# A change to a kernel

A Trainium2 kernel in raw Bass for eight cores. Each change is traced through the code before it is run; then its result is given, and at the end why.

## The inputs

From the reference program:

~~~python
kernel_name = 'mk_cond_seq_d1_seqx_r2_6d04ed'
~~~

The reference program's inputs, by name, type and shape, before any split over the cores:

~~~text
x: float32 [16, 512, 512]
cond_1024: float32 [16, 512]
L0_cond_ln1_w: float32 [512]
L0_cond_ln1_b: float32 [512]
L0_cond_ln2_w: float32 [512]
L0_cond_ln2_b: float32 [512]
L0_cond_wq: float32 [512, 512]
L0_cond_bq: float32 [512]
L0_cond_wk: float32 [512, 512]
L0_cond_bk: float32 [512]
L0_cond_wv: float32 [512, 512]
L0_cond_bv: float32 [512]
L0_cond_wo: float32 [512, 512]
L0_cond_bo: float32 [512]
L0_cond_wt_attn: float32 [512, 1024]
L0_cond_bt_attn: float32 [1024]
L0_cond_wt_ffn: float32 [512, 1024]
L0_cond_bt_ffn: float32 [1024]
L0_cond_w1: float32 [512, 2048]
L0_cond_b1: float32 [2048]
L0_cond_w2: float32 [2048, 512]
L0_cond_b2: float32 [512]
~~~

## The kernel

This version passes the check below. Parts that the changes do not touch are left out, as marked.

~~~python
from contextlib import ExitStack
import concourse.bass as bass
from concourse import mybir
ALU = mybir.AluOpType
ACT = mybir.ActivationFunctionType
AX = mybir.AxisListType
F32 = mybir.dt.float32
F32R = mybir.dt.float32r
P = 128
HI, LO = 0, 1
PASSES = [(HI, HI), (HI, LO), (LO, HI)]
Q_LO, Q_HI, K_HI, K_LO = range(4)
STACK_PARTS = [slice(Q_HI, K_HI + 1), slice(Q_LO, K_HI + 1, 2), slice(Q_HI, K_LO + 1, 2)]
EPS = 1e-5
DMA = 16
VECS = ("ln1_w", "ln1_b", "ln2_w", "ln2_b", "bq", "bk", "bv", "bt_attn", "bt_ffn", "b1")
def r(ap):
    return ap.bitcast(F32R)
def wait(eng, sem, value):
    if value > 0:
        eng.wait_ge(sem, value)
def conditioned_layer(nc, x, condT_in, vecs, wq, wk, wv, wo, bo, wt_attn, wt_ffn, w1, w2, b2, out):
    NB, T, D = x.shape
    KF = w1.shape[0]
    HD = 32
    NH = D // HD
    TT = T // P
    KD = D // P
    HG = P // HD
    NG = NH // HG
    RING = 8
    SUB = 4
    VW = 2 * HD + 1
    HALF = D // 2
    SCALE = float(HD) ** -0.5
    assert TT == SUB and KD == SUB and NG == SUB and NH == 16 and T == 512 and D == 512 and NB == 2
# ... lines 37 to 50 left out
    def sb(name, shape):
        n = 4
        for s in shape[1:]:
            n *= s
        return at(name, shape, take(n))
    ident = sb("ident", [P, P])
    vec = sb("vec", [P, n_vec])
    condT = sb("condT", [P, KD, NB])
    one_plus = sb("one_plus", [P, 2, KD, NB])
    shift_part = sb("shift_part", [P, 2, 2, KD, NB])
    mod = sb("mod", [P, 2, 2, KD, NB])
    minus_half = sb("minus_half", [P, TT])
    stats = sb("stats", [P, TT, 6])
    mean_var = sb("mean_var", [P, TT, 2])
    neg_mean = sb("neg_mean", [P, TT])
    var_eps = sb("var_eps", [P, TT])
    rstd = sb("rstd", [P, TT])
    xz = sb("xz", [P, TT, D])
    xt = sb("xt", [P, T])
    xnT_place = take(2 * KD * T * 4)
    xnT = at("xnT", [P, 2, KD, T], xnT_place)
    staging = sb("staging", [P, 4, T])
    bo_b = sb("bo_b", [P, D])
    b2_b = sb("b2_b", [P, D])
    w_o = sb("w_o", [P, 2, KD, D])
# ... lines 76 to 85 left out
    TILE = T * 4
    p_place, pf_place, halves_place, attnT_place = take(8 * TILE), take(4 * TILE), take(4 * TILE), take(8 * TILE)
    p_hi = at("p_hi", [P, 4, T], p_place)
    p_lo = at("p_lo", [P, 4, T], p_place + 4 * TILE)
    p_full = at("p_full", [P, 4, T], pf_place)
    u_place = take(2 * TILE)
    u_sb = at("u_sb", [VW, 2, T], u_place)
    rows = at("rows", [P, 2, T], u_place)
    ROW = 96
    halves = at("halves", [P, 2, 2, T], halves_place)
    third_halves = at("third_halves", [P, 2, T], qkv_place + (FRING - 1) * 2 * D * 4)
    attnT = at("attnT", [P, 2, NG, T], attnT_place)
    wt_raw = [[at(f"wt_raw_attn{h}", [P, KD, D], p_place + h * 4 * TILE) for h in range(2)],
              [at(f"wt_raw_ffn{h}", [P, KD, D], xnT_place + h * 4 * TILE) for h in range(2)]]
    w_raw = {"k": at("w_raw_k", [P, 2, KD, HALF], pf_place), "q": at("w_raw_q", [P, 2, KD, HALF], halves_place),
             "v": at("w_raw_v", [P, 2, KD, HALF], p_place), "o": at("w_raw_o", [P, 2, KD, HALF], p_place + 4 * TILE)}
# ... lines 102 to 108 stand in the diff
    f_mod = at("f_mod", [P, KD, T], stack_place)
    v_op = sb("v_op", [P, TT, NH, VW])
    res = [xz, halves[:].rearrange("p g c t -> p (g c) t")]
    zrows = staging
    lnT, fnT = [attnT, xnT], [xnT, attnT]
    hid, hid_full = p_hi, p_full
    with ExitStack() as whole:
        def sem(name):
            return whole.enter_context(nc.semaphore(name))
        ps = [whole.enter_context(nc.psum_tensor(f"ps{i}", [P, 512], F32)) for i in range(8)]
        ST, S, G, TR, U = ps[0:2], ps[2:4], ps[4:6], ps[6], ps[7]
        ACC, HB, TB = ps[0:4], ps[4:6], ps[6:8]
        vec_landed, cond_landed, bias_landed = sem("vec_landed"), sem("cond_landed"), sem("bias_landed")
        wt_landed = [[[sem(f"wt_landed{i}_{h}_{k}") for k in range(0, KD, 2)] for h in range(2)] for i in range(2)]
        w_landed = {(n, h): sem(f"w_landed_{n}{h}") for n in "kqvo" for h in range(2)}
        x0_landed = [sem(f"x0_landed{i}") for i in range(2)]
        ident_zero, ident_done, half_done, ones_done = sem("ident_zero"), sem("ident_done"), sem("half_done"), sem("ones_done")
        t_ready, t_copied, t_turned = sem("t_ready"), sem("t_copied"), sem("t_turned")
        mod_step, mod_done = sem("mod_step"), sem("mod_done")
        w_hi_done, w_lo_done = sem("w_hi_done"), sem("w_lo_done")
        x_landed, stats_done, mv_done = sem("x_landed"), sem("stats_done"), sem("mv_done")
        moments_done, rstd_done, z_done = sem("moments_done"), sem("rstd_done"), sem("z_done")
        x_turned, xt_copied, xn_hi, xn_lo = sem("x_turned"), sem("xt_copied"), sem("xn_hi"), sem("xn_lo")
        qk_ready, qk_hi, qk_lo = sem("qk_ready"), sem("qk_hi"), sem("qk_lo")
        stack_landed = [sem(f"stack_landed{i}") for i in range(RING)]
        v_ready, v_hi, v_lo = sem("v_ready"), sem("v_hi"), sem("v_lo")
        o_ready = sem("o_ready")
        s_ready, max_done = sem("s_ready"), sem("max_done")
        neg_turned, neg_copied = sem("neg_turned"), sem("neg_copied")
        neg_landed = [sem(f"neg_landed{i}") for i in range(2)]
        st_ready, exp_done, av_done = sem("st_ready"), sem("exp_done"), sem("av_done")
        split_dve, split_pool = sem("split_dve"), sem("split_pool")
# ... lines 141 to 147 stand in the diff
        frstd_done, fz_done, f_turned = sem("frstd_done"), sem("fz_done"), sem("f_turned")
        ft_copied, fn_hi, fn_lo, b2_added = sem("ft_copied"), sem("fn_hi"), sem("fn_lo"), sem("b2_added")
        fw_landed = [sem(f"fw_landed{i}") for i in range(RAW)]
        fw_hi_first, fw_lo_first, fw_hi, fw_lo = sem("fw_hi_first"), sem("fw_lo_first"), sem("fw_hi"), sem("fw_lo")
        h_ready, gelu_done, hid_hi, hid_lo = sem("h_ready"), sem("gelu_done"), sem("hid_hi"), sem("hid_lo")
        down_done, acc_ready, acc_read, out_stored = sem("down_done"), sem("acc_ready"), sem("acc_read"), sem("out_stored")
        W_PIECES = [("k", 0), ("q", 0), ("v", 0), ("k", 1), ("q", 1), ("v", 1), ("o", 0), ("o", 1)]
        W_SPLIT_AT = {36: ("v", 0), 41: ("k", 1), 45: ("q", 1), 47: ("v", 1), 48: ("o", 0), 49: ("o", 1)}
        def whole_slot(t):
            return [SUB * t + s for s in range(SUB)]
# ... lines 158 to 168 left out
                return SPREAD[i]
            return FIRST.get((kind, n), slots) if b == -1 else slots
        def evacuated_at(b, i):
            kind, rel, n, _ = UNITS[i]
            if b == -1 and n == 1 and kind in "kq":
                return 54 + (kind == "q")
            if (kind, rel, n) == ("k", 1, 1):
                return 53
            if (kind, rel, n) == ("k", 0, 3) and b:
                return 18
# ... lines 179 to 185 stand in the diff
        STACK_AT = {-1: {45: [(1, 0)], 47: [(1, 1)], 48: [(1, 2)], 49: [(1, 3)],
                         56: [(1, 4)], 60: [(1, 5)], 61: [(1, 6)], 62: [(1, 7)]},
                    0: STACK_LATE | {12: [(0, 8)], 13: [(0, 9)], 14: [(0, 10)], 16: [(0, 11)],
                                     26: [(0, 12)], 27: [(0, 13)], 29: [(0, 14)], 32: [(0, 15)]},
                    1: {0: [(0, 7)], 10: [(0, 8)], 11: [(0, 9)], 13: [(0, 10)], 16: [(0, 11)],
                        26: [(0, 12)], 27: [(0, 13)], 29: [(0, 14)], 32: [(0, 15)]}}
        WARM_UP = 15
        STEPS = NB * KF
        FIRST_PIECES = 2 * AHEAD
        FW_LOAD_AT = {40: 0, 41: 1, 42: 2, 43: 3, 53: 4, 60: 5, 61: 6}
        FW_SPLIT_AT = {52: 0, 57: 2, 58: 1, 60: 3, 62: 4}
        FIRST_ORDER = [0, 2, 1, 3, 4, 5]
# ... lines 198 to 204 stand in the diff
        TURN_STEP = {10 + f: f for f in range(KD)}
        DONE_STEP = {KF + 1: 0, STEPS: 1}
        CONDITION_AT = {slot: (1 - i // KD, i % KD) for i, slot in enumerate((49, 51, 52, 54, 55, 57, 58, 60))}
        T_COPY_AT, T_TURN_AT, MODULATION_AT = {55: 1, 61: 0}, {62: 1, 63: 0}, 63
# ... lines 209 to 215 stand in the diff
        UNMAXED = NH * NB - 4
        def halves_for(bb, g):
            return third_halves if (bb, g) == (NB - 1, 2) else halves[:, g % 2]
        def f_bank(f):
            return TR if f % 2 == 0 else G[1]
        def u_bank(head):
            return S[0] if head >= UNMAXED and head % 2 == 0 else U
        def splits_on_pool(n):
            return n % SUB in POOL_KT[n // 64]
        def tile_split(eng, n):
# ... lines 226 to 232 left out
        def bank_freed(b, i):
            freed = {"k": qk_lo, "q": qk_lo, "v": v_lo, "o": res_done}
            j, back = i - 2, 0
            while True:
                if j < 0:
                    j, back = j + len(UNITS), back + 1
                kind, rel, n, _ = UNITS[j]
                if b - back < -1:
                    return freed[kind], 0
                if not 0 <= b - back + rel < NB:
                    j -= 2
# ... lines 244 to 250 stand in the diff
                    j, back = j + len(TURNS), back + 1
                _, kind, rel, n = TURNS[j]
                if b - back < -1:
                    return freed[kind], 0
                if not 0 <= b - back + rel < NB or kind == "f" and f_bank(n) is not TR:
                    j -= 1
                    continue
                return freed[kind], (8 if kind == "neg" else KD) * (b - back + rel) + n + 1
        def passes(one_pass):
            for b in range(-1, NB):
# ... lines 261 to 279 left out
        def out_projection(pe, bank, n, part):
            for m in range(4 * part, 4 * part + 4):
# ... lines 282 to 294 left out
        with nc.Block() as block:
            @block.tensor
            def _(pe):
# ... lines 298 to 310 left out
                def project(b, i, part):
                    kind, rel, n, subs = UNITS[i]
                    bank, bb = G[i % 2], b + rel
                    if part == 0:
# ... lines 315 to 318 left out
                    if kind in "qk":
                        if kind == "k" and n == 0:
                            wait(pe, xn_lo, KD * bb + part + 1)
                        for j, (a, c) in enumerate(PASSES):
                            last = pe.matmul(bank[:], r(w_at[kind][:, a, part, n * P:(n + 1) * P]),
                                             r(lnT[bb][:, c, part, :]), start=(part == 0 and j == 0),
                                             stop=(part == KD - 1 and j == 2))
                        if part == KD - 1:
                            last.then_inc(qk_ready, 1)
                    elif kind == "v":
                        half, tile = n // 2, 2 * (n % 2) + part // 2
                        o = bank[:, (part // 2) * HALF:(part // 2 + 1) * HALF]
                        for k in (2 * (part % 2), 2 * (part % 2) + 1):
# ... lines 332 to 335 left out
                        if part == 3:
                            last.then_inc(v_ready, 1)
                    else:
                        if n == 0 and part == 0:
                            wait(pe, attn_lo, NG * (bb + 1))
                        last = out_projection(pe, bank, n, part)
                        if part == 2:
                            last.then_inc(o_ready, 1)
                def attend(b, live, tau):
                    rel, h, kt = lagging(tau, 3)
                    if rel in live:
# ... lines 347 to 361 left out
                def up(i, parts=range(KD)):
                    b, c = i // KF, i % KF
                    if parts[0] == 0:
                        wait(pe, gelu_done, i - 1)
                        if i == 0:
                            wait(pe, res_done, TT)
                        if i == 1:
                            wait(pe, ft_copied, KD)
                        fw_split(pe, 2 * i)
                    for k in parts:
                        if c == 0:
                            wait(pe, fn_lo, KD * b + k + 1)
                        for j, (a, d) in enumerate(PASSES):
                            last = pe.matmul(HB[i % 2][:], r(w1_ring[:, i % FRING, a, k, :]), r(fnT[b][:, d, k, :]),
# ... lines 376 to 384 stand in the diff
                            n = 64 * b + tau
                            wait(pe, exp_done, n - 1)
                            if s == 0 and t % 2 == 0:
                                wait(pe, neg_landed[t // 2 % 2], DMA * (4 * b + t // 4 + 1))
                            pe.matmul(ST[tau % 2][:], r(stack[0:97, 1, t % RING, s * P:(s + 1) * P]),
                                      r(stack[0:97, 0, t % RING, :]), start=True, stop=True).then_inc(st_ready, 1)
                        rel, h = (t + 4) // NH, (t + 4) % NH
                        if rel in live:
                            m = 64 * (b + rel) + SUB * h + s
                            wait(pe, max_done, m - 1)
# ... lines 395 to 398 left out
                        if s == 2:
                            attend(b, live, tau)
                        for i, (_, rel, _, _) in enumerate(UNITS):
                            for part, slot in enumerate(unit_slots(b, i)):
                                if slot == tau and rel in live:
                                    project(b, i, part)
                        for i, (when, kind, rel, n) in enumerate(TURNS):
                            if when != tau or rel not in live or (kind == "x" and b == -1):
                                continue
                            if kind == "neg":
                                wait(pe, max_done, 64 * (b + rel) + 8 * n + 8)
# ... lines 410 to 415 stand in the diff
                                wait(pe, rows_done, TT * (b + rel + 1))
                                bank = f_bank(n) if kind == "f" else TR
                                if bank is TR:
                                    wait(pe, *turn_bank_freed(b, i))
                                else:
                                    wait(pe, res_done, TT)
                                    wait(pe, ft_copied, n - 1)
                                for q in range(TT):
                                    last = pe.transpose(bank[:, q * P:(q + 1) * P], rows_of[:, q, n * P:(n + 1) * P], ident[:])
# ... lines 425 to 430 left out
                        if s != 2:
                            attend(b, live, tau)
# ... lines 433 to 468 left out
                    if c < KF - 1:
                        last.then_inc(down_done, 1)
                for i in range(STEPS + 1):
                    if i == 0:
                        attend(NB, {-1}, 0)
                        attend(NB, {-1}, 1)
                    if UP_AT[63][0] < i + 1 < STEPS:
                        up(i + 1)
                    if i == 1:
# ... lines 478 to 483 stand in the diff
                            pe.wait_ge(attn_lo, NG * NB)
                            pe.wait_ge(ft_copied, KD)
                        wait(pe, res_done, TT + n - 1)
                        for part in range(3):
                            last = out_projection(pe, TB[n % 2], n, part)
                        last.then_inc(o_ready, 1)
                    if i in TURN_STEP:
                        f = TURN_STEP[i]
                        wait(pe, fz_done, TT * NB)
                        wait(pe, ft_copied, KD + f - 1)
# ... lines 494 to 499 left out
            def _(act):
# ... lines 501 to 504 left out
                def round_fw(j):
# ... lines 506 to 511 left out
                    if j == 2 * (FRING - 1):
                        wait(act, attn_lo, NG + 3)
# ... lines 514 to 519 left out
                def evacuate(b, i):
                    kind, rel, n, _ = UNITS[i]
                    bank, bb = G[i % 2], b + rel
                    if kind in "qk":
                        wait(act, qk_ready, unit_index(kind, bb, n) + 1)
                        if kind == "k":
                            for j in range(HG):
                                wait(act, stack_landed[(n + 1) % 2 * HG + j], 3 * DMA * (2 * bb + (n + 1) // 2))
                        part, bias = (K_HI, col["bk"]) if kind == "k" else (Q_HI, col["bq"])
                        act.activation(r(staging[:, part, :]), bank[:], ACT.Identity,
                                       bias=vec[:, bias + n:bias + n + 1]).then_inc(qk_hi, 1)
                    elif kind == "v":
# ... lines 532 to 534 left out
                        act.activation(r(v_op[:, k:k + 2, h:h + 8, 0:HD]),
# ... lines 536 to 541 left out
                def attention_hi(bb, g):
                    wait(act, normed, NG * bb + g + 1)
# ... lines 544 to 547 left out
                    act.activation(r(attnT[:, HI, g, :]), halves_for(bb, g)[:, 0, :], ACT.Identity,
                                   bias=vec[:, col["bv"] + g:col["bv"] + g + 1]).then_inc(attn_hi, 1)
                def modulate_second(b, f, bank):
                    wait(act, f_turned, KD * b + f + 1)
                    wait(act, st_ready, 64 * NB - 16)
                    act.activation(f_mod[:, f, :], bank[:], ACT.Identity, bias=mod[:, 1, 1, f, b:b + 1],
                                   scale=mod[:, 1, 0, f, b:b + 1]).then_inc(ft_copied, 1)
                def one_pass(b, live):
                    if b == 0:
                        act.wait_ge(w_lo_done, len(W_PIECES))
                    for tau in range(64):
                        t, s = tau // SUB, tau % SUB
                        for when, kind, rel, n in TURNS:
                            if when + 1 != tau or rel not in live:
                                continue
                            bb = b + rel
                            if kind == "neg":
                                wait(act, neg_turned, 8 * bb + n + 1)
                                wait(act, neg_landed[n % 2], DMA * (4 * bb + n // 2))
                                act.activation(r(rows[ROW:ROW + 2 * TT, 0, n % 2 * P:(n % 2 + 1) * P]), TR[0:2 * TT, 0:P], ACT.Copy).then_inc(neg_copied, 1)
                            elif kind == "x" and b >= 0:
                                wait(act, x_turned, KD * bb + n + 1)
                                wait(act, xn_lo, KD * bb + n)
                                act.activation(xt[:], TR[:], ACT.Identity, bias=mod[:, 0, 1, n, bb:bb + 1],
                                               scale=mod[:, 0, 0, n, bb:bb + 1]).then_inc(xt_copied, 1)
                        for when, kind, rel, f in TURNS:
                            if kind == "f" and when + F_LAG == tau and rel in live:
# ... lines 575 to 577 left out
                        if 0 in live:
# ... lines 579 to 582 left out
                        if s == 2:
                            rel, h = (0, t - 1) if t >= 1 else (-1, NH - 1)
                            if rel in live:
                                copy_u(b + rel, h)
                        if 0 in live:
# ... lines 588 to 593 left out
                        for i, (kind, rel, _, _) in enumerate(UNITS):
                            if evacuated_at(b, i) == tau and rel in live and kind != "o":
# ... lines 596 to 599 left out
                def modulate_first(f):
# ... lines 601 to 603 left out
                    act.activation((xt, recip_b)[f % 2][:], ps[f][:], ACT.Identity, bias=mod[:, 0, 1, f, 0:1],
                                   scale=mod[:, 0, 0, f, 0:1]).then_inc(xt_copied, 1)
# ... lines 606 to 614 left out
                for i in range(STEPS):
# ... lines 616 to 623 left out
                    if i in ATTN_STEP:
                        attention_hi(NB - 1, ATTN_STEP[i])
# ... lines 626 to 631 left out
            def _(dve):
                def modulation(i):
                    w, b, t = col["ln%d_w" % (i + 1)], col["ln%d_b" % (i + 1)], col[("bt_attn", "bt_ffn")[i]]
                    def over_batch(c):
                        return vec[:, c:c + KD].unsqueeze(2).broadcast_to([P, KD, NB])
                    shift_ps, scale_ps = (part.rearrange("p (f b) -> p f b", f=KD) for part in MOD_BANK[i])
# ... lines 638 to 641 left out
                    dve.tensor_tensor(mod[:, i, 0], one_plus[:, i], over_batch(w), ALU.mult).then_inc(mod_step, 1)
                    dve.tensor_tensor(shift_part[:, i, 0], one_plus[:, i], over_batch(b), ALU.mult).then_inc(mod_step, 1)
# ... lines 644 to 648 left out
                def split_fw(j):
                    hi, lo, words = fw_piece(j)
                    dve.wait_ge(fw_hi, j + 1 - FIRST_PIECES)
                    dve.tensor_tensor(r(lo), words, hi, ALU.subtract).then_inc(fw_lo, 1)
                def split_first_fw(j):
# ... lines 654 to 657 left out
                    dve.tensor_tensor(r(lo), words, hi, ALU.subtract).then_inc(fw_lo_first, 1)
                def split_turned(hi_done, lo_done, to, b, f, tile):
                    dve.tensor_copy(r(to[:, HI, f, :]), tile[:]).then_inc(hi_done, 1)
                    wait(dve, hi_done, KD * b + f + 1)
                    dve.tensor_tensor(r(to[:, LO, f, :]), tile[:], to[:, HI, f, :], ALU.subtract).then_inc(lo_done, 1)
# ... lines 663 to 675 left out
                def evacuate(b, i):
                    kind, rel, n, _ = UNITS[i]
                    bank, bb = G[i % 2], b + rel
                    if kind in "qk":
                        wait(dve, qk_hi, unit_index(kind, bb, n) + 1)
                        hi, lo, bias = (K_HI, K_LO, col["bk"]) if kind == "k" else (Q_HI, Q_LO, col["bq"])
                        dve.scalar_tensor_tensor(r(staging[:, lo, :]), bank[:], vec[:, bias + n:bias + n + 1],
                                                 staging[:, hi, :], ALU.add, ALU.subtract).then_inc(qk_lo, 1)
                    elif kind == "v":
                        wait(dve, v_hi, 4 * bb + n + 1)
                        k, h = 2 * (n % 2), 8 * (n // 2)
                        dve.tensor_tensor(r(v_op[:, k:k + 2, h:h + 8, HD:2 * HD]),
                                          bank[:].rearrange("p (k h e) -> p k h e", k=2, h=8),
                                          v_op[:, k:k + 2, h:h + 8, 0:HD], ALU.subtract).then_inc(v_lo, 1)
                    else:
                        residual(bb, n, bank)
                def split_probabilities(b, live, tau):
                    rel, h, kt = lagging(tau, 1)
                    n = 64 * (b + rel) + SUB * h + kt
                    if rel in live and not splits_on_pool(n):
                        wait(dve, exp_done, n + 1)
                        dve.tensor_tensor(r(p_lo[:, kt, :]), p_full[:, kt, :], p_hi[:, kt, :],
                                          ALU.subtract).then_inc(split_dve, 1)
# ... lines 699 to 706 stand in the diff
                                             vec[:, col["bv"] + g:col["bv"] + g + 1], attnT[:, HI, g, :],
                                             ALU.add, ALU.subtract).then_inc(attn_lo, 1)
                def one_pass(b, live):
                    for tau in range(64):
                        t, s = tau // SUB, tau % SUB
                        for i, (_, rel, _, _) in enumerate(UNITS):
                            if evacuated_at(b, i) + 1 == tau and rel in live:
                                evacuate(b, i)
                        rel, h = (t + 4) // NH, (t + 4) % NH
                        if rel in live:
# ... lines 717 to 722 left out
                        split_probabilities(b, live, tau)
                        if 1 in live and b >= 0 and tau in (6, 8, 10, 12):
# ... lines 725 to 728 left out
                        if 1 in live and b >= 0 and tau in (7, 9, 11, 13):
                            i = (tau - 7) // 2
                            wait(dve, stats_done, TT * (b + 1) + i + 1)
                            wait(dve, z_done, TT * (b + 1))
                            dve.bn_aggr(mean_var[:, i, :], stats[:, i, :]).then_inc(mv_done, 1)
                        for i, (kind, rel, n, _) in enumerate(UNITS):
                            if kind == "o" and rel in live and tau == evacuated_at(b, i) + 2:
                                second_stats(b + rel, n)
                            if kind == "o" and rel in live and tau == evacuated_at(b, i) + 3:
                                second_moments(b + rel, n)
                        for when, kind, rel, f in TURNS:
# ... lines 740 to 745 stand in the diff
                            elif kind == "f" and tau == when + F_LAG + 1:
                                if f == 0:
                                    wait(dve, qk_ready, 2 * KD * NB)
                                    wait(dve, v_ready, 4 * NB)
                                wait(dve, ft_copied, KD * bb + f + 1)
                                split_turned(fn_hi, fn_lo, fnT[bb], bb, f, f_mod[:, f, :])
                        if b == NB - 1 and tau in FW_SPLIT_AT:
                            split_first_fw(FW_SPLIT_AT[tau])
                        if tau in RECIP_AT and RECIP_AT[tau][0] in live:
                            rel, g = RECIP_AT[tau]
# ... lines 756 to 761 left out
                        for i, slot in enumerate(ROWS2_AT):
                            if b != NB - 1 or slot != tau:
                                continue
                            if i == 0:
                                dve.wait_ge(frstd_done, 1)
                                for h in range(NH - HG, NH):
                                    wait(dve, stack_landed[h % RING], 3 * DMA * 2 * NB)
                            dve.tensor_scalar(zrows[:, i, :], res[0][:, i, :], neg_mean[:, i:i + 1], rstd[:, i:i + 1],
                                              ALU.add, ALU.mult).then_inc(fz_done, 1)
# ... lines 771 to 778 left out
                for i in range(TT):
                    dve.tensor_scalar(xz[:, i, :], xz[:, i, :], neg_mean[:, i:i + 1], rstd[:, i:i + 1],
                                      ALU.add, ALU.mult).then_inc(z_done, 1)
                dve.wait_ge(vec_landed, DMA)
                modulation(0)
                for f in range(KD):
                    dve.wait_ge(xt_copied, f + 1)
                    split_turned(xn_hi, xn_lo, lnT[0], 0, f, (xt, recip_b)[f % 2])
                passes(one_pass)
                for i in range(STEPS + 1):
# ... lines 789 to 796 left out
                    if i < STEPS:
                        wait(dve, gelu_done, i + 1)
                        downs(dve, i - 1)
                        if i < 2:
                            wait(dve, av_done, 64 * NB - 2 + 2 * i)
                        dve.tensor_copy(r(hid[:, 2 * (i % 2) + HI, :]), hid_full[:, i % 2, :]).then_inc(hid_hi, 1)
                        wait(dve, hid_hi, i + 1)
                        dve.tensor_tensor(r(hid[:, 2 * (i % 2) + LO, :]), hid_full[:, i % 2, :],
                                          hid[:, 2 * (i % 2) + HI, :], ALU.subtract).then_inc(hid_lo, 1)
                    if i == 0:
# ... lines 807 to 812 stand in the diff
                        residual(NB - 1, RES_STEP[i], TB[RES_STEP[i] % 2])
                    if i in STATS_STEP:
                        second_stats(NB - 1, STATS_STEP[i])
                        second_moments(NB - 1, STATS_STEP[i])
                    if i in TURN_STEP:
                        f = TURN_STEP[i]
                        if f == 0:
                            wait(dve, o_ready, TT * NB)
                        wait(dve, ft_copied, KD * (NB - 1) + f + 1)
                        split_turned(fn_hi, fn_lo, fnT[NB - 1], NB - 1, f, f_mod[:, f, :])
# ... lines 823 to 826 left out
            def _(pool):
                def moments(bb, sems):
                    mv, moments, rs = sems
                    wait(pool, mv, TT * (bb + 1))
                    pool.tensor_scalar(neg_mean[:], mean_var[:, :, 0], -1.0, 0.0, ALU.mult, ALU.add).then_inc(moments, 1)
                    pool.tensor_scalar(var_eps[:], mean_var[:, :, 1], EPS, 1.0, ALU.add, ALU.mult).then_inc(moments, 1)
# ... lines 833 to 836 left out
                def normal_rows(i, rows_in, rows_out, z):
                    pool.tensor_scalar(rows_out[:, i, :], rows_in[:, i, :], neg_mean[:, i:i + 1], rstd[:, i:i + 1],
                                       ALU.add, ALU.mult).then_inc(z, 1)
                def second_rows(bb, i):
                    if i == 0:
                        for h in range(NH - HG, NH):
# ... lines 843 to 851 left out
                    wait(pool, fz_done, TT * bb + i + 1)
                    pool.tensor_tensor(res[bb][:, i, :], res[bb][:, i, :], b2_b[:], ALU.add).then_inc(b2_added, 1)
                def split_probabilities(b, live, tau):
                    rel, h, kt = lagging(tau, 1)
                    n = 64 * (b + rel) + SUB * h + kt
                    if rel in live and splits_on_pool(n):
                        wait(pool, exp_done, n + 1)
                        pool.tensor_tensor(r(p_lo[:, kt, :]), p_full[:, kt, :], p_hi[:, kt, :],
                                           ALU.subtract).then_inc(split_pool, 1)
                def split_weight(n, h):
# ... lines 862 to 879 stand in the diff
                pool.wait_ge(ones_done, 1)
                pool.memset(v_op[:, :, :, 2 * HD:VW], 1.0).then_inc(ones_done, 1)
                pool.wait_ge(ones_done, 2)
                moments(0, FIRST_NORM)
                for n, h in W_PIECES:
                    split_weight(n, h)
                for b in range(NB):
# ... lines 887 to 895 stand in the diff
                            normal_rows(ROWS_AT[tau], xz, xz, z_done)
                        if b == NB - 1 and tau in RESID_AT:
                            residual_bias(0, RESID_AT[tau])
# ... lines 899 to 906 stand in the diff
                for i in range(TT):
                    second_rows(1, i)
                for b in range(NB):
                    for i in range(TT):
                        add_b2(b, i)
            @block.sync
            def _(sp):
                def heads_out(bb, h):
                    j, g = h % HG, h // HG
                    wait(sp, u_copied, NH * bb + h + 1)
                    wait(sp, recip_done, NG * bb + g)
                    sp.dma_start(sums[16 * j:16 * j + 16, :], u_sb[2 * HD:VW, h % 2, :]).then_inc(sum_landed[h % 2], DMA)
                    if j == 0 and (bb, g) == (NB - 1, 2):
                        wait(sp, qk_ready, 2 * KD * NB)
                        wait(sp, v_ready, 4 * NB)
                    elif j == 0:
                        wait(sp, attn_lo, NG * bb + g - 1)
                    for c in range(2):
                        sp.dma_start(halves_for(bb, g)[HD * j:HD * (j + 1), c, :],
                                     u_sb[HD * c:HD * (c + 1), h % 2, :]).then_inc(halves_landed[h % 2], DMA)
                def load_condition(i, weight):
                    for h in (1, 0):
                        for k in range(0, KD, 2):
# ... lines 930 to 942 stand in the diff
                        fw_split(sp, j - RAW)
                    words = raw[:, j % RAW, :]
                    if j % 2 == 0:
                        sp.dma_start(words.rearrange("p (k n) -> p k n", k=KD), w1[c]).then_inc(fw_landed[j % RAW], DMA)
                    else:
                        sp.dma_start(words, w2[c * P:(c + 1) * P, :]).then_inc(fw_landed[j % RAW], DMA)
                def store(b):
                    for q in range(TT):
                        wait(sp, acc_read, TT * b + q + 1)
                        sp.dma_start(out_v[b, :, q, :], res[b][:, q, :]).then_inc(out_stored, DMA)
                def one_pass(b, live):
                    for tau in range(64):
# ... lines 955 to 961 left out
                        for when, kind, rel, n in TURNS:
                            if kind == "neg" and when + 2 == tau and rel in live:
                                bb = b + rel
                                wait(sp, neg_copied, 8 * bb + n + 1)
                                h = 2 * n % RING
                                sp.dma_start(stack[96:97, 0, h:h + 2, :].rearrange("a h t -> a (h t)"), rows[ROW:ROW + 2 * TT, 0, n % 2 * P:(n % 2 + 1) * P]
                                             ).then_inc(neg_landed[n % 2], DMA)
                        for rel, h in STACK_AT[b].get(tau, ()):
                            if rel not in live:
                                continue
                            bb, g, j = b + rel, h // HG, h % HG
                            wait(sp, qk_lo, 2 * KD * bb + 2 * g + 2)
                            wait(sp, st_ready, 64 * bb + SUB * (h - RING) + 4)
                            for i, parts in enumerate(STACK_PARTS):
                                sp.dma_start(stack[HD * i:HD * (i + 1), :, h % RING, :],
                                             staging[HD * j:HD * (j + 1), parts, :]).then_inc(stack_landed[h % RING], DMA)
                        if s == 0:
                            rel, h = (0, t - 2) if t >= 2 else (-1, t + NH - 2)
                            if rel in live:
# ... lines 981 to 988 stand in the diff
                                wait(sp, v_ready, 4 * NB)
                            load_fw(FW_LOAD_AT[tau])
                sp.dma_start(condT[:], condT_in).then_inc(cond_landed, DMA)
                for i in range(2):
                    sp.dma_start(xz[:, 2 * i:2 * i + 2, :], x_v[0, :, 2 * i:2 * i + 2, :]).then_inc(x0_landed[i], DMA)
                load_condition(0, wt_attn)
                sp.dma_start(vec[:], vecs).then_inc(vec_landed, DMA)
                W_IN = {"k": wk, "q": wq, "v": wv, "o": wo}
                for n, h in (("k", 0), ("q", 0), ("k", 1), ("q", 1)):
# ... lines 998 to 1005 left out
                load_condition(1, wt_ffn)
                passes(one_pass)
                for i in range(STEPS):
                    if i == 0:
                        load_fw(RAW + 3)
                        heads_out(NB - 1, NH - 2)
                        heads_out(NB - 1, NH - 1)
                    if i == RECIP_STEP:
                        recip_rows(NB - 1, NG - 1)
# ... lines 1015 to 1022 stand in the diff
                    if i == KF + 2:
                        store(0)
                store(NB - 1)
                sp.wait_ge(out_stored, DMA * TT * NB)
CORES = 8
def build_program(shapes):
    nc = bass.Bass("TRN2", target_bir_lowering=False)
    args = [nc.dram_tensor(name, shape, F32, kind="ExternalInput").ap() for name, shape in shapes.items()]
    args.append(nc.dram_tensor("layer_out", shapes["x_part"], F32, kind="ExternalOutput").ap())
    conditioned_layer(nc, *args)
    return nc
def kernel(**inputs):
# ... lines 1035 to 1038 left out
    D = x.shape[2]
# ... lines 1040 to 1042 left out
    shared = {
        "vecs": np.ascontiguousarray(np.concatenate([layer[name] for name in VECS]).reshape(-1, P).T),
# ... lines 1045 to 1051 left out
    for core in range(CORES):
        mine = slice(core * n, (core + 1) * n)
        own = {"x_part": np.ascontiguousarray(x[mine]),
               "condT": np.ascontiguousarray(cond[mine].T.reshape(D // P, P, n).transpose(1, 0, 2))}
# ... lines 1056 to 1059 left out
~~~

## The check

Each version is built for the chip and then run in the instruction-level simulator with its race detector on. The run must end, and the outputs must be finite and agree with the reference within bounds. A version can fail by a data race, a semaphore race, a deadlock, NaN or inf, wrong values, a read of memory that it has not written, or a refusal by the build. The simulator fills memory that was never written with NaN and refuses most reads of bytes that still belong to an earlier tile. The race detector takes semaphore waits and drains, with what follows from them, as order. Queue order serves between TensorE's matmuls and transposes, except in the row-tile case below; on another engine it does not order a compute instruction's write after an earlier compute instruction's read, whatever the distance. It also counts as data races, when nothing orders them, two engines on one PSUM bank and 32-partition quadrant, reads included; two matmuls from different row tiles of one tiling mode into one bank and quadrant; and two Pool instructions in which different Q7 cores both read or both write the same 16 partitions, the cores being counted from each operand's start partition. A wait on an engine's compute instruction covers its earlier compute instructions. Most reads of SBUF or PSUM bytes last written under another tensor's name are refused, padding included.

## Change 1, to the kernel above

~~~diff
--- before.py
+++ after.py
@@ -102,7 +102,9 @@
     recip_b = sb("recip_b", [P, T])
     t_rows = [[at(f"t_rows_attn{h}", [NB, D], attnT_place + h * TILE) for h in range(2)], [xt, recip_b]]
     sums = sb("sums", [HG * 16, T // 16])
-    recips = sb("recips", [HG * 16, T // 16])
+    recips = sb("recips", [HG * 16, 3, T // 16])
+    head_ones_raw = sb("head_ones_raw", [P, P])
+    head_ones = sb("head_ones", [P, P])
     neg_max = sb("neg_max", [P, 2, 2, TT])
     stack_place = take(2 * RING * T * 4)
     stack = at("stack", [P, 2, RING, T], stack_place)
@@ -141,7 +143,9 @@
         u_copied, halves_added, normed = sem("u_copied"), sem("halves_added"), sem("normed")
         halves_landed = [sem(f"halves_landed{i}") for i in range(2)]
         sum_landed = [sem(f"sum_landed{i}") for i in range(2)]
-        recip_done, recip_row_landed, recip_b_landed = sem("recip_done"), sem("recip_row_landed"), sem("recip_b_landed")
+        recip_full, recip_hi, recip_done = sem("recip_full"), sem("recip_hi"), sem("recip_done")
+        recip_row_landed, recip_spread = sem("recip_row_landed"), sem("recip_spread")
+        head_ones_step = sem("head_ones_step")
         attn_hi, attn_lo = sem("attn_hi"), sem("attn_lo")
         resid_landed, resid_ready, res_done = sem("resid_landed"), sem("resid_ready"), sem("res_done")
         fstats_done, fmv_done, fmoments_done = sem("fstats_done"), sem("fmv_done"), sem("fmoments_done")
@@ -179,7 +183,8 @@
             return unit_slots(b, i)[-1] + 1
         TURNS = sorted([(36 if t == 8 else SUB * t + 1, "neg", (t + 2) // NH, (t + 2) % NH // 2) for t in range(0, NH, 2)]
                        + [(23, "x", 1, 0), (27, "x", 1, 1), (30, "x", 1, 2), (34, "x", 1, 3)]
-                       + [(50, "f", -1, 0), (51, "f", -1, 1), (53, "f", -1, 2), (54, "f", -1, 3)])
+                       + [(50, "f", -1, 0), (51, "f", -1, 1), (53, "f", -1, 2), (54, "f", -1, 3)]
+                       + [(32, "recip", 0, 0), (46, "recip", 0, 1), (62, "recip", 0, 2), (14, "recip", -1, 3)])
         ATTN_AT = [{37: (0, 0), 51: (0, 1)}, {3: (-1, 2), 18: (-1, 3), 47: (0, 0), 54: (0, 1)}]
         RECIP_AT = {23: (0, 0), 39: (0, 1), 55: (0, 2), 7: (-1, 3)}
         STACK_LATE = {45: [(1, 0)], 47: [(1, 1)], 48: [(1, 2)], 49: [(1, 3)], 57: [(1, 4)], 58: [(1, 5)], 60: [(1, 6)]}
@@ -198,7 +203,7 @@
         UP_AT = {55: (0, [0]), 56: (0, [1]), 57: (0, [2]), 59: (0, [3]),
                  60: (1, [0]), 61: (1, [1]), 62: (1, [2]), 63: (1, [3])}
         F_LAG = 1
-        ATTN_STEP, RECIP_STEP = {1: 2, 3: 3}, 1
+        ATTN_STEP, RECIP_STEP, SPREAD_STEP = {1: 2, 3: 3}, 1, 2
         O_STEP = {4 + n: n for n in range(TT)}
         RES_STEP = {5 + n: n for n in range(TT)}
         STATS_STEP = {6 + n: n for n in range(TT)}
@@ -209,7 +214,7 @@
         T_BANKS = [[ps[4], ps[5]], [ps[0], ps[1]]]
         MOD_BANK = [[ps[7][:, 0:KD * NB], ps[6][:, 0:KD * NB]], [ps[7][:, h * KD * NB:(h + 1) * KD * NB] for h in range(2)]]
         POOL_KT = [(3,), (1, 3)]
-        NORMALISE_AT = [{32: (0, 0), 48: (0, 1)}, {0: (-1, 2), 16: (-1, 3), 32: (0, 0), 52: (0, 1)}]
+        ADD_HALVES_AT = {27: (0, 0), 43: (0, 1), 59: (0, 2), 11: (-1, 3)}
         MOMENTS_AT, ROWS_AT = 15, {16: 0, 17: 1, 19: 2, 20: 3}
         RESID_AT = {4: 0, 6: 1, 8: 2, 10: 3}
         MOMENTS2_AT, ROWS2_AT = 44, [47, 47, 48, 48]
@@ -244,7 +249,7 @@
                     continue
                 return freed[kind], unit_index(kind, b - back + rel, n) + 1
         def turn_bank_freed(b, i):
-            freed = {"neg": neg_copied, "x": xt_copied, "f": ft_copied}
+            freed = {"neg": neg_copied, "x": xt_copied, "f": ft_copied, "recip": normed}
             j, back = i - 1, 0
             while True:
                 if j < 0:
@@ -376,9 +381,14 @@
                                              start=(k == 0 and j == 0), stop=(k == KD - 1 and j == 2))
                     if parts[-1] == KD - 1:
                         last.then_inc(h_ready, 1)
+                def spread_recips(bb, g):
+                    wait(pe, recip_row_landed, 2 * DMA * (NG * bb + g + 1))
+                    pe.matmul(TR[:], r(head_ones[ROW:ROW + 2 * HG, :]), r(rows[ROW:ROW + 2 * HG, 1, :]),
+                              start=True, stop=True).then_inc(recip_spread, 1)
                 def one_pass(b, live):
                     if b == 0:
                         pe.wait_ge(ones_done, 2)
+                        pe.wait_ge(head_ones_step, 4)
                     for tau in range(64):
                         t, s = tau // SUB, tau % SUB
                         if 0 in live:
@@ -410,6 +420,9 @@
                                 wait(pe, *turn_bank_freed(b, i))
                                 pe.transpose(TR[0:2 * TT, 0:P], neg_max[:, n % 2].rearrange("p h q -> p (h q)"),
                                              ident[:]).then_inc(neg_turned, 1)
+                            elif kind == "recip":
+                                wait(pe, *turn_bank_freed(b, i))
+                                spread_recips(b + rel, n)
                             else:
                                 rows_done, rows_of, turned = ((z_done, xz, x_turned) if kind == "x"
                                                               else (fz_done, zrows, f_turned))
@@ -478,6 +491,9 @@
                         attend(NB, {-1}, 2)
                     if i:
                         down(i - 1)
+                    if i == SPREAD_STEP:
+                        wait(pe, normed, NG * NB - 1)
+                        spread_recips(NB - 1, NG - 1)
                     if i in O_STEP:
                         n = O_STEP[i]
                         if n == 0:
@@ -699,8 +715,18 @@
                 def reciprocals(bb, g):
                     for i in range(2):
                         wait(dve, sum_landed[i], DMA * (8 * bb + 2 * g + 2))
-                    wait(dve, recip_row_landed, DMA * (NG * bb + g))
-                    dve.reciprocal(recips[:], sums[:]).then_inc(recip_done, 1)
+                    wait(dve, recip_row_landed, 2 * DMA * (NG * bb + g))
+                    dve.reciprocal(recips[:, 0, :], sums[:]).then_inc(recip_full, 1)
+                    wait(dve, recip_full, NG * bb + g + 1)
+                    dve.tensor_copy(r(recips[:, 1, :]), recips[:, 0, :]).then_inc(recip_hi, 1)
+                    wait(dve, recip_hi, NG * bb + g + 1)
+                    dve.tensor_tensor(r(recips[:, 2, :]), recips[:, 0, :], recips[:, 1, :],
+                                      ALU.subtract).then_inc(recip_done, 1)
+                def normalise(bb, g):
+                    wait(dve, recip_spread, NG * bb + g + 1)
+                    wait(dve, halves_added, NG * bb + g + 1)
+                    a = halves_for(bb, g)[:, 0, :]
+                    dve.tensor_tensor(a, TR[:], a, ALU.mult).then_inc(normed, 1)
                 def attention_lo(bb, g):
                     wait(dve, attn_hi, NG * bb + g + 1)
                     dve.scalar_tensor_tensor(r(attnT[:, LO, g, :]), halves_for(bb, g)[:, 0, :],
@@ -740,6 +766,8 @@
                             if rel not in live:
                                 continue
                             bb = b + rel
+                            if kind == "recip" and tau == when + 1:
+                                normalise(bb, f)
                             if kind == "x" and b >= 0 and tau == when + 2:
                                 wait(dve, xt_copied, KD * bb + f + 1)
                                 split_turned(xn_hi, xn_lo, lnT[bb], bb, f, xt)
@@ -807,6 +835,8 @@
                         split_first_fw(5)
                     if i == RECIP_STEP:
                         reciprocals(NB - 1, NG - 1)
+                    if i == SPREAD_STEP:
+                        normalise(NB - 1, NG - 1)
                     if i in ATTN_STEP:
                         attention_lo(NB - 1, ATTN_STEP[i])
                     if i in RES_STEP:
@@ -862,18 +892,23 @@
                     hi, lo, words = w_piece(n, h)
                     pool.wait_ge(w_hi_done, W_PIECES.index((n, h)) + 1)
                     pool.tensor_tensor(r(lo), words, hi, ALU.subtract).then_inc(w_lo_done, 1)
-                def normalise(bb, g):
+                def add_halves(bb, g):
                     for i in range(2):
                         wait(pool, halves_landed[i], 2 * DMA * (8 * bb + 2 * g + 2))
                     a = halves_for(bb, g)[:, 0, :]
                     pool.tensor_tensor(a, a, halves_for(bb, g)[:, 1, :], ALU.add).then_inc(halves_added, 1)
-                    wait(pool, halves_added, NG * bb + g + 1)
-                    wait(pool, recip_b_landed, DMA * (NG * bb + g + 1))
-                    pool.tensor_tensor(a, a, recip_b[:], ALU.mult).then_inc(normed, 1)
                 pool.memset(ident[:], 0.0).then_inc(ident_zero, 1)
                 pool.wait_ge(ident_zero, 1)
                 pool.affine_select(out=ident[:], in_=ident[:], compare_op=ALU.not_equal, fill=1.0, base=0,
                                    pattern=[[-1, P]], channel_multiplier=1).then_inc(ident_done, 1)
+                pool.memset(head_ones_raw[:], 0.0).then_inc(head_ones_step, 1)
+                for part in range(2):
+                    pool.wait_ge(head_ones_step, part + 1)
+                    pool.affine_select(out=head_ones_raw[:], in_=head_ones_raw[:], compare_op=ALU.not_equal,
+                                       fill=1.0, base=-ROW - HG * part, pattern=[[-1, HG], [0, HD]],
+                                       channel_multiplier=1).then_inc(head_ones_step, 1)
+                pool.wait_ge(head_ones_step, 3)
+                pool.tensor_copy(r(head_ones[:]), head_ones_raw[:]).then_inc(head_ones_step, 1)
                 pool.memset(minus_half[:], -0.5).then_inc(half_done, 1)
                 pool.wait_ge(half_done, 1)
                 pool.memset(stack[96:97, 1, :, :], 1.0).then_inc(ones_done, 1)
@@ -887,9 +922,9 @@
                     live = {rel for rel in (-1, 0, 1) if 0 <= b + rel < NB}
                     for tau in range(64):
                         split_probabilities(b, live, tau)
-                        if tau in NORMALISE_AT[b]:
-                            rel, g = NORMALISE_AT[b][tau]
-                            normalise(b + rel, g)
+                        if tau in ADD_HALVES_AT and ADD_HALVES_AT[tau][0] in live:
+                            rel, g = ADD_HALVES_AT[tau]
+                            add_halves(b + rel, g)
                         if b == 0 and tau == MOMENTS_AT:
                             moments(1, FIRST_NORM)
                         if b == 0 and tau in ROWS_AT:
@@ -899,8 +934,7 @@
                         if b == NB - 1 and tau == MOMENTS2_AT:
                             moments(0, SECOND_NORM)
                 split_probabilities(NB, {-1}, 0)
-                normalise(1, 2)
-                normalise(1, 3)
+                add_halves(NB - 1, NG - 1)
                 for i in range(TT):
                     residual_bias(1, i)
                 moments(1, SECOND_NORM)
@@ -930,13 +964,10 @@
                             sp.dma_start(wt_raw[i][h][:, k:k + 2], weight[h, :, k:k + 2]).then_inc(wt_landed[i][h][k // 2], DMA)
                 def recip_rows(bb, g):
                     wait(sp, recip_done, NG * bb + g + 1)
-                    wait(sp, recip_b_landed, DMA * (NG * bb + g))
-                    sp.dma_start(rows[ROW:ROW + HG, 1, :], recips[:]).then_inc(recip_row_landed, DMA)
-                def recip_spread(bb, g):
-                    wait(sp, recip_row_landed, DMA * (NG * bb + g + 1))
-                    wait(sp, normed, NG * bb + g)
-                    sp.dma_start(recip_b[:], rows[ROW:ROW + HG, 1, :].unsqueeze(1).broadcast_to([HG, HD, T])
-                                 ).then_inc(recip_b_landed, DMA)
+                    wait(sp, recip_spread, NG * bb + g)
+                    for part in range(2):
+                        sp.dma_start(rows[ROW + HG * part:ROW + HG * (part + 1), 1, :],
+                                     recips[:, 1 + part, :]).then_inc(recip_row_landed, DMA)
                 def load_fw(j):
                     i, c = j // 2, j // 2 % KF
                     if j >= RAW:
@@ -981,8 +1012,6 @@
                                 heads_out(b + rel, h)
                         if tau - 1 in RECIP_AT and RECIP_AT[tau - 1][0] in live:
                             recip_rows(b + RECIP_AT[tau - 1][0], RECIP_AT[tau - 1][1])
-                        if tau - 4 in RECIP_AT and RECIP_AT[tau - 4][0] in live:
-                            recip_spread(b + RECIP_AT[tau - 4][0], RECIP_AT[tau - 4][1])
                         if b == NB - 1 and tau in FW_LOAD_AT:
                             if FW_LOAD_AT[tau] == 0:
                                 wait(sp, qk_ready, 2 * KD * NB)
@@ -1015,8 +1044,6 @@
                     if i + AHEAD + 1 < STEPS:
                         load_fw(2 * (i + AHEAD + 1))
                         load_fw(2 * (i + AHEAD + 1) + 1)
-                    if i == RECIP_STEP:
-                        recip_spread(NB - 1, NG - 1)
                     if i == 4:
                         wait(sp, attn_lo, NG * NB)
                         sp.dma_start(res[1], x_v[1]).then_inc(resid_landed, DMA)
~~~

### Trace

1. Hunks in order.
- `recips` becomes [64, 3, 32]; `head_ones_raw` and `head_ones`, [128, 128] each, are new.
- Semaphores: `recip_full`, `recip_hi`, `recip_spread`, `head_ones_step` in, `recip_b_landed` out.
- `TURNS` gets four "recip" entries (32, 46, 62, and 14 with rel -1) on bank `TR`.
- `SPREAD_STEP` = 2; `ADD_HALVES_AT` replaces `NORMALISE_AT`; `turn_bank_freed` maps "recip" to `normed`.
- PE: `spread_recips`, a wait on `head_ones_step`, the new turn branch, the tail call.
- DVE: `reciprocals` makes full, hi and lo; `normalise` moves here and reads `TR`.
- Pool: `add_halves` keeps only the sum; `head_ones` is built.
- SP: two row DMAs per group on `recip_row_landed`; the broadcast into `recip_b` goes.

2. Space. Growth is 256 + 512 + 512 = 1280 bytes. Printed sizes: ident 512, small vectors 544, xz 8192, xt 2048, xnT 16384, staging 8192, bo_b and b2_b 4096, w_o 16384, p/pf/halves/attnT 49152, u 4096, recip_b 2048, sums 128, old recips 128, neg_max 64, stack 32768, v_op 16640. That is 161376. `n_vec` and the q/k/v region are in left-out lines; about 240 and 3·16384 = 49152 are natural sizes, giving 210768, or 212048 after the change. The Trainium skill (SBUF page) gives about 208 KiB usable, 212992. It is tight but fits on this estimate; lines 76 to 85 are left out, so the total is not certain.

3. `head_ones`. The memset makes `head_ones_step` 1. The selects wait 1 and 2, the copy waits 3 and makes 4. The expression is -96 - 4·part + p - j over j = 0..3 and 32 repeats. It is zero at p = 96 + 4·part + j, so row 96+j and row 100+j hold ones in columns 32j..32j+31. The pattern 4·32 = 128 equals the free size, though the AP has one free dimension; whether the builder objects is not shown. Every Pool operand starts at partition 0, so the cores keep their partitions. PE waits 4 at b = 0, before the first spread (at b = -1 rel 0 is not live).

4. The matmul. Both operands are partitions 96:104, K = 8, M = 128, N = 512, one bank. Start 96 is a legal row tile. Output row m is hi_j + lo_j for j = m // 32, which matches `halves`, whose head j sits at 32j. Does another row tile of the same mode meet it in `TR`? The other printed writers of `TR` are transposes of 128-partition inputs and, in the tail, the output projection's matmuls, also on 128 partitions, and each is separated by its reader's semaphore. Closed.

5. Who writes the moving bytes? Part 0 goes to rows 96:100 and part 1 to 100:104, index 1, under the name `rows`. Each DMA moves 64·32 = 2048 elements into 4·512, the order the old one had. `u_sb` covers partitions 0..64 and the neg copies use index 0, so neither touches these bytes. `recips[:, 1]` and `[:, 2]` are written through `r(...)` before the DMA, as `staging` is before `stack`.

6. Counts on `recip_row_landed`. Each group adds 32. First group (0,0): PE waits 32. Group (1,0): 160. Last (1,3): 256. Can one DMA's part stand in for the other's? The waits ask for the total of all issued DMAs. The next pair needs `recip_done` and `wait(sp, recip_spread, NG * bb + g)`, and that spread itself waited for the full total. No mixing is possible.

7. Reuse of `recips`. DVE waits `2 * DMA * (NG * bb + g)` before writing part 0, so both old DMAs have read parts 1 and 2. Those DMAs followed `recip_done`, the last read of part 0. The copy waits `recip_full`, the subtraction waits `recip_hi`. `sums` is refilled after `recip_done`, which covers the reciprocal. `rows` is overwritten only after the previous spread. All closed.

8. `TR` reuse. Sorted turns: 1 neg, 9 neg, 14 recip, 17 neg, 23 x, 25 neg, 27 x, 30 x, 32 recip, 34 x, 36 neg, 41 neg, 46 recip, 49 neg, 50 to 54 f, 57 neg, 62 recip.
- Pass 0: recip 32 waits x 30's `xt_copied` 4·1+2+1 = 7; x 34 waits `normed` 1. Recip 46 waits neg 41's copy. Neg 49 waits `normed` 2.
- Recip 62 waits neg 57's copy. Pass 1, neg 1 finds the old recip 62: `normed` 4·0+2+1 = 3.
- Pass 1, recip 14 waits neg 9's copy and neg 17 waits `normed` 4. Recip 62 gives `normed` 7.
The factor KD = 4 equals NG, so counts agree. At b = 0 the 62 entry of pass -1 is skipped as not live.

9. The tail. PE at i = 2 waits `normed` 7, then 256 on the rows. `TR` is `TB[0]`, next written by the output projection at i = 4 after `attn_lo` 8, which follows `attn_hi` and `normed` 8. Ups use ps[4:6], downs are named for `ACC`, and the late attend uses `U` or `S[0]`. No bank conflict between the DVE read and a PE write or ACT read appears.

10. Could the new waits form a cycle? Pass 0: DVE 23 makes recip_done 1, SP 24 sends rows, Pool 27 adds, PE 32 spreads, DVE 33 normalises, PE 34 goes on. Middle: 39, 40, 43, 46, 47, then ACT's attention at 51. Pass end: 55, 56, 59, 62, 63, with attention at tau 3. Wrap: 7, 8, 11, 14, 15, attention at 18. SP at 56 in pass 1 waits `attn_lo` 6 for head 12; that group was normalised at 47 and ACT takes it at 54, so PE 62 is not needed. In the tail DVE step 1 makes recip_done 8, SP step 1 sends, PE step 2 spreads after down(1), which needs DVE step 1 only; DVE step 2 normalises; ACT attends at step 3. No cycle.

11. `halves`. DVE's `normalise` waits `halves_added` NG·bb+g+1, so the Pool sum is visible. Last head of group 0 goes out at tau 20, group 1 at 36, group 2 at 52, group 3 at tau 4; adds are at 27, 43, 59, 11. Pool waits 2·16·(8bb+2g+2): 64 for the first, 512 for the last. ACT waits `normed`; refills wait `attn_lo` of group g-2. The DVE multiply has one PSUM input and an SBUF output, which is legal.

12. Removed pieces. `recip_b` now serves only its startup uses, so the lost waits protected only the lost broadcast. Hi plus lo keeps the reciprocal near fp32, so the numbers should hold.

13. No fault was found. The riskiest new access is DVE's read of `TR` in `normalise`; `wait(dve, recip_spread, ...)` closes its front and `"recip": normed` its back. Residual risks are the unseen space total and the builder's view of the select pattern. The forecast is a pass.

Verdict before the run: it passes the check (chance of passing: 85 in 100).

### Result

The version passed the check. It also gave the right result on a Trainium2 chip.

## Why change 1 passed

A near version failed with a data race:

~~~text
RaceCondition: Serialization hazard (Pool instruction with Q7 core 6 writing SBUF partitions 96-111 then Pool instruction with Q7 core 0 writing SBUF partitions 96-111): the earlier instruction is Pool instruction #6 and engine Pool is only synchronized with Pool instructions through #5 when the current instruction issues; two Q7 cores both reading, or both writing, the same 16 SBUF partitions at the same time can corrupt data and hang the Pool engine (seen on trn2 hardware). Make the Pool engine wait for the earlier instruction's completion before it issues the current one.
Earlier instruction:
[cut]
~~~

From that version to this one:

~~~diff
--- before.py
+++ after.py
@@ -902,12 +902,12 @@
                 pool.affine_select(out=ident[:], in_=ident[:], compare_op=ALU.not_equal, fill=1.0, base=0,
                                    pattern=[[-1, P]], channel_multiplier=1).then_inc(ident_done, 1)
-                pool.memset(head_ones_raw[ROW:P, :], 0.0).then_inc(head_ones_step, 1)
+                pool.memset(head_ones_raw[:], 0.0).then_inc(head_ones_step, 1)
                 for part in range(2):
                     pool.wait_ge(head_ones_step, part + 1)
-                    pool.affine_select(out=head_ones_raw[ROW:P, :], in_=head_ones_raw[ROW:P, :], compare_op=ALU.not_equal,
-                                       fill=1.0, base=-HG * part, pattern=[[-1, HG], [0, HD]],
+                    pool.affine_select(out=head_ones_raw[:], in_=head_ones_raw[:], compare_op=ALU.not_equal,
+                                       fill=1.0, base=-ROW - HG * part, pattern=[[-1, HG], [0, HD]],
                                        channel_multiplier=1).then_inc(head_ones_step, 1)
                 pool.wait_ge(head_ones_step, 3)
-                pool.tensor_copy(r(head_ones[ROW:P, :]), head_ones_raw[ROW:P, :]).then_inc(head_ones_step, 1)
+                pool.tensor_copy(r(head_ones[:]), head_ones_raw[:]).then_inc(head_ones_step, 1)
                 pool.memset(minus_half[:], -0.5).then_inc(half_done, 1)
                 pool.wait_ge(half_done, 1)
~~~

The place that could most easily have broken is the building of `head_ones` on Pool.

Only partitions 96 to 103 of `head_ones` are read, so filling just `ROW:P` looks natural. The near version did that with `pool.memset(head_ones_raw[ROW:P, :], 0.0)`. There core 0 writes partitions 96-111. The `affine_select` on `ident[:]` starts at 0, so its core 6 writes partitions 96-111. No wait on `ident_done` stands between them. The message gives core 6 first and core 0 second, and its listing is cut. This is the only printed pair of Pool writes in that order with no wait between them: the later `head_ones` instructions follow the `head_ones_step` waits, and `stack[96:97, 1, :, :]` follows the wait on `half_done`.

Here `pool.memset(head_ones_raw[:], 0.0)`, both selects and the copy start at partition 0, so each core keeps its own partitions beside `ident` and `minus_half`. `base=-ROW - HG * part` puts the ones back in rows 96+j and 100+j. Data dependences are held by the `head_ones_step` waits for 1, 2 and 3.

One start-96 write remains, `pool.memset(stack[96:97, 1, :, :], 1.0)`. `pool.wait_ge(half_done, 1)` guards it before, and `pool.wait_ge(ones_done, 1)` after.

The trace in hindsight. The forecast was right. Step 3 decided the core question, for the `head_ones` instructions. Its words "Every Pool operand starts at partition 0" are false for Pool as a whole: `stack[96:97, 1, :, :]` starts at 96, and the waits on `half_done` and `ones_done` protect it, which the trace did not say. Step 11's words that refills wait `attn_lo` of group g-2 do not hold for group (1, 2): its halves go to `third_halves`, and `heads_out` waits there on `qk_ready` and `v_ready` instead. The recounted values hold: 1280 bytes of growth, row waits 32, 160 and 256, `normed` 1, 2, 3, 4 and 7, and halves waits 64 and 512. Step 2 rested on guessed sizes for left-out lines; the result settles that the space fits. It also settles the step 3 doubt whether the builder takes the two-level select pattern.

To carry over. When a setup instruction on Pool is added or narrowed to a partition slice, compare its start partition with those of the other Pool instructions: if different Q7 cores then both read or both write the same 16 partitions, a completion wait or an explicit drain must stand between them, even when the tensors differ.
